# A change to a kernel

A Trainium2 kernel in raw Bass. Each change is traced through the code before it is run; then its result is given, and at the end why.

## The inputs

From the reference program:

~~~python
kernel_name = 'mk_audio_tower_d1_tok_aud1d512_r4_2ed2b3'
~~~

The reference program's inputs, by name, type and shape:

~~~text
x: float32 [64, 5000]
L0_tok_weight: float32 [16, 5000, 128]
L0_tok_bias: float32 [16, 128]
L0_tok_mask: float32 [5000, 128]
L0_attn_W_dq: float32 [128, 64]
L0_attn_W_uq: float32 [64, 128]
L0_attn_W_qr: float32 [64, 16]
L0_attn_W_dkv: float32 [128, 85]
L0_attn_W_ukv: float32 [85, 256]
L0_attn_W_kr: float32 [128, 16]
L0_attn_W_o: float32 [128, 128]
L0_attn_q_ln_g: float32 [64]
L0_attn_q_ln_b: float32 [64]
L0_attn_kv_ln_g: float32 [85]
L0_attn_kv_ln_b: float32 [85]
L0_ffn_gate_w: float32 [64, 128]
L0_ffn_w1: float32 [64, 128, 64]
L0_ffn_w3: float32 [64, 128, 64]
L0_ffn_w2: float32 [64, 64, 128]
L0_ffn_sw1: float32 [128, 128]
L0_ffn_sw3: float32 [128, 128]
L0_ffn_sw2: float32 [128, 128]
~~~

## The kernel

This version passes the check below. Parts that the changes do not touch are left out, as marked.

~~~python
import math
from contextlib import ExitStack
from itertools import islice
import numpy as np
import concourse.bass as bass
from concourse import mybir
ALU = mybir.AluOpType
ACT = mybir.ActivationFunctionType
AX = mybir.AxisListType
F32 = mybir.dt.float32
BF16 = mybir.dt.bfloat16
U32 = mybir.dt.uint32
# ... lines 13 to 15 left out
NCH = 2 * B * (S // 2) // P
GC = G // P
GREM = G - GC * P
UC = GC // 3
UNITS = 6
RING = 2 * UNITS
NH, DH, R = 8, 16, 2
DK = DH + R
QP, KVP, RD = D // 2, 2 * D // 3, D // 8
E, H = 64, 64
SLOTS, SLOTS2 = 64, 32
NCH1 = 5
DIRECT = NCH - 2
ROWS = (E * SLOTS, E * SLOTS2)
PAIRS = E // 2
PG = 4
# ... lines 32 to 37 stand in the diff
POOL_SHARE = (3, 3)
VECTOR_SHARE = (2, 1, 1, 1, 1)
EPS = 1e-5
NEG = -3.0e38
SCALE = 1.0 / math.sqrt(DK)
FAR = 100000.0
C_ID, C_IOTA, C_COS, C_SIN, C_PAR, C_W = 0, 128, 192, 208, 224, 226
C_QKV = 2 * P
M_BEFORE, M_UPTO, M_SAME, M_W = 0, P, 2 * P, 3 * P
def EXPERTS(g):
    slots = SLOTS if g < GROUPS1 else SLOTS2
    count = PG * P // slots
    return (g if g < GROUPS1 else g - GROUPS1) * count, count, slots
def X_BANK(i):
    return (0, 3, 4, 6, 0)[i]
# ... lines 53 to 65 stand in the diff
    return HELD + (2, 2, 4)[t]
def QUARTER(t, n):
    edges = (0, HELD, SPLIT(t), 10, UC)
    return edges[n], edges[n + 1]
def MID_TILE(g):
    return g % 2 + (0 if g < GROUPS1 else 2)
def shape_constants():
    c = np.zeros((P, C_W), np.float32)
    c[:, C_ID:C_ID + P] = np.eye(P)
    c[:, C_IOTA:C_IOTA + E] = np.arange(E)
    c[:, C_COS:C_COS + S] = np.cos(np.arange(S))
    c[:, C_SIN:C_SIN + S] = np.sin(np.arange(S))
    c[:, C_PAR:C_PAR + 2] = np.arange(P)[:, None] // SLOTS == np.arange(2)[None]
# ... lines 79 to 86 left out
def tower_kernel(nc, x, tok_w, tok_b, tok_mask, W_dq, W_uq, W_qr, W_dkv, W_ukv, W_kr, W_o,
                 q_ln_g, q_ln_b, kv_ln_g, kv_ln_b, gate_w, w1, w3, w2, sw1, sw3, sw2, consts, masks, out):
    with ExitStack() as ctx:
# ... lines 90 to 93 left out
        xs_dram, ys_dram = ([nc.dram_tensor(f"expert_{name}_{r + 1}", (ROWS[r], D), F32, kind="Internal").ap()
# ... lines 95 to 145 left out
        g_idx = sb("gather_index", [P, NCH, 2], U32)
# ... lines 147 to 149 left out
        xs = ring_view(0, sum(ROWS) * D // P).rearrange("p (i d) -> p i d", d=D)
        ys = ring_view(6144, sum(ROWS) * D // P).rearrange("p (i d) -> p i d", d=D)
        yg = ring_view(12288, 2 * NCH * D).rearrange("p (i d) -> p i d", d=D)
# ... lines 153 to 189 left out
        s_xs = [sem(f"xs_in{i}") for i in range(GROUPS // 2)]
# ... lines 191 to 200 left out
        s_xn, s_xnT, s_xnTs, s_proj = sem("xn"), sem("xn_transposed"), sem("xnT_copied"), sem("projected")
        s_qkn, s_qkT, s_qkTs, s_qkv, s_kv = (sem("qk_normed"), sem("qk_transposed"), sem("qkT_copied"), sem("qkv"),
                                             sem("qkv_copied"))
        s_prod, s_v = sem("keys_times_query"), sem("values")
        s_sc, s_p, s_o, s_oT, s_oTs, s_att = (sem("scores"), sem("probs"), sem("heads"), sem("o_transposed"),
                                              sem("oT_copied"), sem("attended"))
        s_xf, s_xfT, s_xfTs, s_gate = sem("xf"), sem("xf_transposed"), sem("xfT_copied"), sem("gate_logits")
        s_sel, s_rank, s_slot, s_scat = (sem("selected"), sem("ranked"), sem("slots"),
                                                  [sem("scattered_1"), sem("scattered_2")])
        s_top, s_exp, s_gidx = sem("top2"), sem("top2_exp"), sem("gather_slots")
        s_sh1, s_ssil, s_shs, s_sh2, s_shared = (sem("shared_up"), sem("shared_silu"), sem("shared_mid"),
                                                 sem("shared_down"), sem("shared_added"))
        s_t1, s_xsT, s_m1, s_sil, s_hm, s_t2, s_hT, s_m2, s_ys = (
            sem("xs_transposed"), sem("xsT_copied"), sem("up"), sem("silu"), sem("mid"), sem("mid_transposed"),
            sem("midT_copied"), sem("down"), sem("y_copied"))
        s_hmz = sem("mid_zeroed")
        s_yout = [sem("y_out_1"), sem("y_out_2")]
        s_yg = [sem(f"y_gathered{j}") for j in range(NCH)]
# ... lines 219 to 235 left out
        def _(sp):
# ... lines 237 to 273 left out
            def load_slots(r, i):
                t = 8 * i - (PG * GROUPS1 if r else 0)
                sp.dma_start(xs[:, 8 * i:8 * i + 8, :],
                             xs_dram[r][P * t:P * (t + 8), :].rearrange("(i p) d -> p i d", p=P)).then_inc(s_xs[i], 16)
            def store_group(g):
                r, t = (0, PG * g) if g < GROUPS1 else (1, PG * (g - GROUPS1))
                sp.wait_ge(s_ys, g + 1)
                sp.dma_start(ys_dram[r][P * t:P * (t + PG), :].rearrange("(i p) d -> p i d", p=P),
                             ys[:, PG * g:PG * g + PG, :]).then_inc(s_yout[r], 16)
            sp.wait_ge(s_tok, 3 * (NCH - 1))
            sp.wait_ge(s_scat[0], 16 * 2 * NCH1)
            for i in range(GROUPS1 // 2):
# ... lines 286 to 291 left out
            for g in range(GROUPS1):
                store_group(g)
            sp.wait_ge(s_scat[1], 16 * 2 * (NCH - NCH1))
            for i in range(GROUPS1 // 2, GROUPS // 2):
                load_slots(1, i)
            for g in range(GROUPS1, GROUPS):
# ... lines 298 to 307 left out
            with sp.If(full == 1):
                sp.wait_ge(s_yout[0], 16 * GROUPS1)
# ... lines 310 to 315 left out
        def _(pool):
# ... lines 317 to 336 left out
            def root_qk(j):
                root(s_var_qk, j + 1, 1, 3, s_rstd_qk)
            def root_h2(j):
                root(s_var_h2, j + 1, 3, 4, s_rstd_h2)
            def scatter(j):
                if j == 0:
                    pool.wait_ge(s_zero[0], 32)
                if j == NCH1:
                    pool.wait_ge(s_zero[1], 16)
                pool.wait_ge(s_slot, j + 1)
                for k in range(2):
                    pool.indirect_dma_start(
                        out=xs_dram[j // NCH1], out_offset=bass.IndirectOffsetOnAxis(ap=s_idx[:, j, k:k + 1], axis=0),
                        in_=xf[:, j, :], in_offset=None, bounds_check=ROWS[j // NCH1] - 1, oob_is_err=False).then_inc(s_scat[j // NCH1], 16)
            for c in range(NCH):
# ... lines 352 to 355 left out
                if b >= 0:
                    root_qk(b)
                mask_pieces(POOL_SHARE[1])
                if c >= 1:
                    root_h(c - 1)
                if d >= 0:
                    scatter(d)
            def mid(g):
                pool.wait_ge(s_sil, g + 1)
                if g >= 2:
                    pool.wait_ge(s_t2, g - 1)
                pool.tensor_tensor(hm[g % 2].rearrange("p i (a h) -> p i a h", a=2),
                                   sil[g % 2].rearrange("p i (a h) -> p i a h", a=1).to_broadcast([P, PG, 2, H]),
                                   gt[g % 2].rearrange("p i (a h) -> p i a h", a=2), ALU.mult).then_inc(s_hm, 1)
            pool.wait_ge(s_held, 4)
            pool.wait_ge(s_masked, 6)
# ... lines 372 to 383 stand in the diff
            root_h2(NCH - 2)
            mid(4)
# ... lines 386 to 403 stand in the diff
            def hold_mask(t):
                act.wait_ge(s_mask[t], 16)
                act.copy(bank[MASK_BANK(t)][:], mask[:, t * UC * D:(t * UC + HELD) * D]).then_inc(s_held, 1)
            hold_mask(0)
            hold_mask(1)
            for i in range(5):
                act.wait_ge(s_xTp, i + 1)
                w = min(8, GC - 8 * i) * B
                act.copy(xT[:, 512 * i:512 * i + w], bank[X_BANK(i)][:, 0:w]).then_inc(s_xTs, 1)
            act.wait_ge(s_onesx, 1)
            act.copy(xrem[0:GREM, :], bank[X_BANK(4)][0:GREM, 448:512]).then_inc(s_xTs, 1)
            hold_mask(2)
# ... lines 416 to 428 left out
            def norm_h(j):
                act.wait_ge(s_rstd_h, j + 1)
                if j >= 1:
                    act.wait_ge(s_qkT, j)
                norm(xn, hres[:, j, :], 0).then_inc(s_xn, 1)
            def norm_xf(j):
                act.wait_ge(s_rstd_h2, j + 1)
                norm(xf[:, j, :], hres[:, j, :], 1).then_inc(s_xf, 1)
            def copy_xnT(j):
                act.wait_ge(s_xnT, j + 1)
                act.copy(xnT[:], bank[3][:, 0:P]).then_inc(s_xnTs, 1)
# ... lines 440 to 464 left out
            def copy_oT(j):
                act.wait_ge(s_oT, j + 1)
                act.copy(oT[:], bank[A_BANK(j)][:, 0:P]).then_inc(s_oTs, 1)
            def copy_xfT(j):
                act.wait_ge(s_xfT, j + 1)
                act.copy(xfT[:, P * j:P * j + P], bank[A_BANK(j)][:, 256:384]).then_inc(s_xfTs, 1)
            for c in range(NCH):
# ... lines 472 to 480 left out
                if c == 2:
                    act.wait_ge(s_wTp, 1)
                    act.copy(woT[:], bank[6][:, 0:D]).then_inc(s_wT, 1)
                    act.copy(gwT[:], bank[6][:, D:D + E]).then_inc(s_wT, 1)
                if a >= 0:
                    keep_h(a)
                if d >= 0:
                    copy_oT(d)
                if b >= 0:
                    copy_xnT(b)
                if d >= 0:
                    norm_xf(d)
# ... lines 493 to 500 stand in the diff
                if g >= 2:
                    act.wait_ge(s_m1, g - 1)
                act.copy(xsT[g % 2], bank[T_BANK(g)][:]).then_inc(s_xsT, 1)
            def silu(g):
                act.wait_ge(s_m1, g + 1)
                if g >= 2:
                    act.wait_ge(s_hm, g - 1)
                both = bank[U_BANK(g)][:].rearrange("p (i f) -> p i f", f=2 * H)
                if g < GROUPS1:
                    for par in range(2):
                        act.activation(gt[g % 2][:, :, H * par:H * par + H], both[:, :, H:2 * H], ACT.Identity,
                                       scale=cst[:, C_PAR + par:C_PAR + par + 1])
                act.activation(sil[g % 2], both[:, :, 0:H], ACT.Silu).then_inc(s_sil, 1)
            def copy_midT(g):
                act.wait_ge(s_t2, g + 1)
                if g >= 2:
                    act.wait_ge(s_m2, g - 1)
                act.copy(hT[g % 2], bank[M_BANK(g)][:]).then_inc(s_hT, 1)
            def copy_y(g):
                act.wait_ge(s_m2, g + 1)
                act.copy(ys[:, PG * g:PG * g + PG, :], bank[Y_BANK(g)][:].rearrange("p (i d) -> p i d", d=D)).then_inc(s_ys, 1)
            def silu_shared(i):
                act.wait_ge(s_sh1, i + 1)
                if i == 1:
                    act.wait_ge(s_shs, 1)
                act.activation(ssil, bank[1][:], ACT.Silu).then_inc(s_ssil, 1)
            def score_exp(first, last):
                act.wait_ge(s_top, last)
# ... lines 529 to 589 stand in the diff
                if g < GROUPS:
                    silu(g)
                if g + 2 < GROUPS:
                    copy_xsT(g + 2)
                if GROUPS1 < g <= GROUPS:
# ... lines 595 to 600 stand in the diff
            with act.If(full == 1):
                with act.Fori(0, PAIRS) as i:
                    for j in range(NCH):
                        act.wait_ge(s_f1, i * NCH + (j + 1))
                        act.activation(f_sil, bank[0][:, 0:4 * H].rearrange("p (a f) -> p a f", a=2)[:, :, 0:H],
                                       ACT.Silu).then_inc(s_fsil, 1)
                        act.wait_ge(s_ft, i * NCH + (j + 1))
                        act.copy(f_midT, bank[1][:, 0:P]).then_inc(s_fT, 1)
        @block.tensor
        def _(pe):
            pe.wait_ge(s_cst, 16)
            pe.wait_ge(s_x, 16)
# ... lines 613 to 620 left out
            def sum_genes(j, n):
# ... lines 622 to 626 left out
                elif n % 4 == 2:
# ... lines 628 to 643 left out
            def turn_xn(j):
                pe.wait_ge(s_xn, j + 1)
                if j >= 1:
                    pe.wait_ge(s_kv, 2 * j)
                if 1 <= j <= DIRECT:
                    pe.wait_ge(s_prod, j)
                pe.transpose(bank[3][:, 0:P], xn, ident).then_inc(s_xnT, 1)
            def project(j):
                pe.wait_ge(s_xnTs, j + 1)
                pe.matmul(bank[3][:, C_QKV:C_QKV + QP + KVP], xnT[:], wproj[:], start=True, stop=True).then_inc(s_proj, 1)
            def turn_qk(j):
                pe.wait_ge(s_qkn, j + 1)
                pe.transpose(bank[3][0:QP, 0:P], qkn[:, 0:QP], ident)
                pe.transpose(bank[3][0:KVP, P:2 * P], qkn[:, QP:], ident).then_inc(s_qkT, 1)
            def qkv(j):
# ... lines 659 to 667 left out
                                  start=True, stop=True)
                for par in range(2):
                    for hf in range(2):
                        last = pe.matmul(bank[3][64 * hf:64 * hf + 64, D * par:D * par + D],
                                         ckvT[0:KVP, 64 * par:64 * par + 64], wukv[0:KVP, 0:D], start=True, stop=True)
                last.then_inc(s_qkv, 1)
            def values(j):
                pe.wait_ge(s_kv, 2 * j + 1)
                for par in range(2):
                    for hf in range(2):
                        last = pe.matmul(bank[3][64 * hf:64 * hf + 64, D * par:D * par + D],
                                         ckvT[0:KVP, 64 * par:64 * par + 64], wukv[0:KVP, D:2 * D], start=True, stop=True)
                last.then_inc(s_v, 1)
            def turn_o(j):
                pe.wait_ge(s_o, j + 1)
                if 1 <= j < NCH - 1:
                    pe.wait_ge(s_slot, j)
                pe.transpose(bank[A_BANK(j)][:, 0:P], o[:], ident).then_inc(s_oT, 1)
            def attend(j):
                pe.wait_ge(s_oTs, j + 1)
                pe.matmul(bank[A_BANK(j)][:, P:P + D], oT[:], woT[:], start=True, stop=True).then_inc(s_att, 1)
            def turn_xf(j):
                pe.wait_ge(s_xf, j + 1)
                pe.transpose(bank[A_BANK(j)][:, 256:384], xf[:, j, :], ident).then_inc(s_xfT, 1)
            def gate(j):
                pe.wait_ge(s_xfTs, j + 1)
                pe.matmul(bank[A_BANK(j)][:, 384:384 + E], xfT[:, P * j:P * j + P], gwT[:], start=True, stop=True).then_inc(s_gate, 1)
            def rank_tokens(j):
                pe.wait_ge(s_sel, j + 1)
                pe.wait_ge(s_top, j + 1)
                first = 0 if j < NCH1 else NCH1
                last = pe.matmul(bank[A_BANK(j)][:, 448:448 + E], ltri[:], msel[:, j], start=True, stop=(j == first))
                for i in range(first, j):
                    last = pe.matmul(bank[A_BANK(j)][:, 448:448 + E], ones[:], msel[:, i], start=False, stop=(i == j - 1))
                last.then_inc(s_rank, 1)
            for c in range(NCH):
# ... lines 704 to 716 left out
                if project_b:
                    turn_xn(b)
                sum_genes(c, 0)
                if attend_d:
                    attend(d)
                if project_b:
                    project(b)
                for n in range(1, 4):
                    sum_genes(c, n)
                if attend_d:
                    turn_xf(d)
                if project_b:
                    turn_qk(b)
                sum_genes(c, 4)
                if attend_d:
                    gate(d)
                if project_b:
                    qkv(b)
                if attend_d:
                    rank_tokens(d)
                sum_genes(c, 5)
                if project_b:
# ... lines 739 to 744 stand in the diff
                if g >= 1:
                    pe.wait_ge(s_xsT, g if g <= GROUPS1 else g - 1)
                for i in range(PG):
                    last = pe.transpose(bank[T_BANK(g)][:, i * P:(i + 1) * P], xs[:, PG * g + i, :], ident)
                last.then_inc(s_t1, 1)
            def up(g):
                first, count, slots = EXPERTS(g)
                pe.wait_ge(s_xsT, g + 1)
# ... lines 753 to 760 stand in the diff
                    last = pe.matmul(bank[U_BANK(g)][row:row + slots, tile * P:(tile + 1) * P],
                                     xsT[g % 2][:, l * slots:(l + 1) * slots],
                                     w13[:, first + l].rearrange("p a h -> p (a h)"), start=True, stop=True)
                last.then_inc(s_m1, 1)
            def turn_mid(g):
                pe.wait_ge(s_hm, g + 1)
                if g >= 1:
                    pe.wait_ge(s_hT, g if g <= GROUPS1 else g - 1)
                if g == GROUPS1:
                    pe.wait_ge(s_kv, 2 * NCH)
                for i in range(PG):
                    last = pe.transpose(bank[M_BANK(g)][:, i * P:(i + 1) * P], hm[MID_TILE(g)][:, i, :], ident)
                last.then_inc(s_t2, 1)
            def down(g):
                first, count, slots = EXPERTS(g)
                pe.wait_ge(s_hT, g + 1)
# ... lines 777 to 783 stand in the diff
                    pe.wait_ge(s_flag, 1)
                for n in range(count // 2):
                    row, tile = 2 * n * slots % P, 2 * n * slots // P
                    last = pe.matmul(bank[Y_BANK(g)][row:row + 2 * slots, tile * D:(tile + 1) * D],
                                     hT[g % 2][:, 2 * n * slots:2 * (n + 1) * slots], w2p[:, first // 2 + n, :],
                                     start=True, stop=True)
                last.then_inc(s_m2, 1)
# ... lines 791 to 868 stand in the diff
            last.then_inc(s_total, 1)
            turn_xs(GROUPS1)
            turn_xs(GROUPS1 + 1)
            for g in range(GROUPS1, GROUPS + 2):
                if g < GROUPS:
                    up(g)
                if GROUPS1 < g <= GROUPS:
                    turn_mid(g - 1)
                if g >= GROUPS1 + 2:
# ... lines 878 to 883 stand in the diff
                pe.wait_ge(s_ys, GROUPS)
                for j in range(NCH):
                    if j >= 1:
                        pe.wait_ge(s_fgate, j)
                    for i in range(NCH):
                        m = M_UPTO if i < j else M_SAME if i == j else M_BEFORE
                        last = pe.matmul(bank[6][:, 0:E], m_bf[:, m:m + P], sel_bf[:, i, :], start=(i == 0), stop=(i == NCH - 1))
                    last.then_inc(s_fpos, 1)
                with pe.Fori(0, PAIRS) as i:
                    for j in range(NCH):
                        pe.wait_ge(s_facc, i * NCH + (j + 1))
                        pe.matmul(bank[0][:, 0:4 * H], xfT[:, P * j:P * j + P],
                                  w13[:].rearrange("p e a h -> p (e a h)")[:, bass.ds(i * (4 * H), 4 * H)],
# ... lines 897 to 900 left out
                        pe.matmul(bank[2][:, 0:D], f_midT, w2p[:].rearrange("p i d -> p (i d)")[:, bass.ds(i * D, D)],
                                  start=True, stop=True).then_inc(s_f2, 1)
        @block.vector
        def _(dve):
# ... lines 905 to 935 left out
            def mask_pieces(n):
                for j, t, held in islice(pieces, n):
# ... lines 938 to 945 left out
                    elif j == 0:
# ... lines 947 to 972 left out
                    main, turned = query, query_rope
                else:
                    main, turned = qcat[:, :, 0:DH], qcat[:, :, DH:DK]
                mark(dve.tensor_tensor(pr[:, :, :, 0:DH], keys[:, :, :, 0:DH], over_keys(main, n), ALU.mult))
                dve.tensor_tensor(pr[:, :, :, DH:DK], keys[:, :, :, DH:DK], over_keys(turned, n), ALU.mult).then_inc(s_prod, 1)
                dve.wait_ge(s_prod, j + 1)
                marked()
                then(dve.tensor_reduce(raw(j), prod[:, 0:n * f].rearrange("p (s d) -> p s d", d=DK), AX.X, ALU.add))
                then(dve.memset(raw(j)[0:64, (n - 1) * NH:n * NH], NEG))
            def less_max(j):
                n = 2 * j + 2
                sv = raw(j).rearrange("p (s h) -> p s h", h=NH)
# ... lines 985 to 991 stand in the diff
                pv = raw(j).rearrange("p (s h) -> p s h", h=NH)
                mark(dve.tensor_reduce(mx[:, 1, :], pv.rearrange("p s h -> p h s"), AX.X, ALU.add))
                pr = prod[:, 0:n * D].rearrange("p (f d) -> p f d", d=DH)
# ... lines 995 to 1003 stand in the diff
                aggregate(0, 1, s_var_h)
            def stats_qk(j):
                dve.wait_ge(s_proj, j + 1)
                mark(dve.bn_stats(stats[:, 1, :], bank[3][:, C_QKV:C_QKV + QP]))
                mark(dve.bn_stats(stats[:, 2, :], bank[3][:, C_QKV + QP:C_QKV + QP + KVP]))
                marked()
                aggregate(1, 3, s_var_qk)
            def norm_qk(j):
                dve.wait_ge(s_rstd_qk, j + 1)
                norm(qkn[:, 0:QP], bank[3][:, C_QKV:C_QKV + QP], 1)
                norm(qkn[:, QP:], bank[3][:, C_QKV + QP:C_QKV + QP + KVP], 2).then_inc(s_qkn, 1)
            def add_attended(j):
                dve.wait_ge(s_att, j + 1)
                then(dve.tensor_tensor(hres[:, j, :], hres[:, j, :], bank[A_BANK(j)][:, P:P + D], ALU.add))
                then(dve.bn_stats(stats[:, 3, :], hres[:, j, :]))
                aggregate(3, 4, s_var_h2)
            def choose(j):
                dve.wait_ge(s_gate, j + 1)
                logits = bank[A_BANK(j)][:, 384:384 + E]
                then(dve.max(top[:, j, :], logits))
                dve.tensor_scalar(msel[:, j], logits, top[:, j, 1:2], None, ALU.is_ge).then_inc(s_sel, 1)
                dve.max_index(topi[:, j, :], top[:, j, :], logits).then_inc(s_top, 1)
            def place(j):
                dve.wait_ge(s_rank, j + 1)
                dve.wait_ge(s_top, j + 1)
                for k in range(2):
                    mark(dve.scalar_tensor_tensor(rjunk[:, k], iota, topi[:, j, k:k + 1], bank[A_BANK(j)][:, 448:448 + E],
                                                  ALU.is_equal, ALU.mult, accum_out=rank[:, k:k + 1]))
                marked()
                slots = float(SLOTS if j < NCH1 else SLOTS2)
                for k in range(2):
                    mark(dve.tensor_scalar(slot[:, j, k:k + 1], topi[:, j, k:k + 1], slots, rank[:, k:k + 1], ALU.mult, ALU.add))
                mark(dve.tensor_scalar(far(j), rank[:], slots, FAR, ALU.is_ge, ALU.mult))
                marked()
                dve.tensor_tensor(s_idx[:, j, :], slot[:, j, :], far(j), ALU.add).then_inc(s_slot, 1)
            def gather_slots(r, first, last):
                dve.tensor_scalar(g_idx[:, first:last], slot[:, first:last], float(ROWS[r] - 1), None, ALU.min).then_inc(s_gidx, 1)
            mask_pieces(LEAD)
            for c in range(NCH):
                a, b, d = c - 1, c - 2, c - 3
                mask_pieces(VECTOR_SHARE[0])
                if d >= 0:
                    add_attended(d)
                if b >= 0:
                    stats_qk(b)
                if c == 1:
                    turn_rope()
                mask_pieces(VECTOR_SHARE[1])
                if b >= 0:
                    norm_qk(b)
                mask_pieces(VECTOR_SHARE[2])
                if d >= 0:
                    choose(d)
                mask_pieces(VECTOR_SHARE[3])
                if d >= 0:
                    place(d)
                if a >= 0:
                    stats_h(a)
                if b >= 0:
                    scores(b)
# ... lines 1064 to 1070 stand in the diff
                    dve.wait_ge(s_mrem, 16)
                    dve.tensor_tensor(wrem[0:GREM], wrem[0:GREM],
                                      mrem[0:GREM, :].rearrange("p (a n) -> p a n", a=1).to_broadcast([GREM, S, D]),
                                      ALU.mult).then_inc(s_remm, 1)
            def shared_mid(i):
                dve.wait_ge(s_ssil, i + 1)
                dve.tensor_tensor(shs, ssil, bank[5][:], ALU.mult).then_inc(s_shs, 1)
            def add_shared(i):
                dve.wait_ge(s_sh2, i + 1)
                hv = hres[:, 4 * i:4 * i + 4, :].rearrange("p j d -> p (j d)")
                dve.tensor_tensor(hv, hv, bank[7][:], ALU.add).then_inc(s_shared, 1)
            def mid(g):
                slots = EXPERTS(g)[2]
                dve.wait_ge(s_sil, g + 1)
                dve.wait_ge(s_t2, g - 1)
                for r in range(P // slots):
                    rows, half = slice(slots * r, slots * (r + 1)), r % 2 * H
                    last = dve.tensor_tensor(hm[MID_TILE(g)][rows, :, half:half + H], sil[g % 2][rows],
                                             bank[U_BANK(g)][rows].rearrange("p (i f) -> p i f", f=2 * H)[:, :, H:2 * H], ALU.mult)
                last.then_inc(s_hm, 1)
            def weights(first, last):
                n = slice(first, last)
                dve.wait_ge(s_exp, 1 if first == 0 else 2)
                then(dve.tensor_scalar(ew[:, 1, n], ew[:, 0, n], 1.0, None, ALU.add))
                then(dve.reciprocal(ew[:, 2, n], ew[:, 1, n]))
                then(dve.scalar_tensor_tensor(ew[:, 0, n, 0], ew[:, 2, n, 0], 1e-20, ew[:, 2, n, 1], ALU.add, ALU.add))
                then(dve.reciprocal(ew[:, 0, n, 1], ew[:, 0, n, 0]))
                for i in range(2):
                    mark(dve.scalar_tensor_tensor(wts[:, n, i], ew[:, 2, n, i], ROUTE_SCALE, ew[:, 0, n, 1], ALU.mult, ALU.mult))
# ... lines 1100 to 1139 stand in the diff
            marked()
            then(dve.scalar_tensor_tensor(flag[:, 0:1], flag[:, 1:2], float(SLOTS // SLOTS2), flag[:, 0:1], ALU.mult, ALU.max))
# ... lines 1142 to 1153 stand in the diff
                dve.wait_ge(s_fm, 16)
                mark(dve.tensor_copy(m_bf, m_in))
                for j in range(NCH):
                    then(dve.tensor_scalar(pick, iota, topi[:, j, 0:1], None, ALU.is_equal))
                    dve.scalar_tensor_tensor(sel_bf[:, j, :], iota, topi[:, j, 1:2], pick, ALU.is_equal, ALU.add).then_inc(s_fsel, 1)
                    dve.wait_ge(s_fsel, j + 1)
                for j in range(NCH):
                    if j >= 1:
                        dve.wait_ge(s_fgate, j)
                    then(dve.scalar_tensor_tensor(pick, iota, topi[:, j, 0:1], wts[:, j, 0:1].to_broadcast([P, E]),
                                                  ALU.is_equal, ALU.mult))
                    mark(dve.scalar_tensor_tensor(gates[:, j, :], iota, topi[:, j, 1:2], wts[:, j, 1:2].to_broadcast([P, E]),
                                                  ALU.is_equal, ALU.mult))
# ... lines 1167 to 1173 left out
                with dve.Fori(0, PAIRS) as i:
                    for j in range(NCH):
# ... lines 1176 to 1180 left out
                        gj = gates[:, j, bass.ds(i * 2, 2)].rearrange("p (a b) -> p a b", b=1)
# ... lines 1182 to 1210 left out
~~~

## The check

Each version is built for the chip and then run in the instruction-level simulator with its race detector on. The run must end, and the outputs must be finite and agree with the reference within bounds. A version can fail by a data race, a semaphore race, a deadlock, NaN or inf, wrong values, a read of memory that it has not written, or a refusal by the build. The simulator fills memory that was never written with NaN and refuses most reads of bytes that still belong to an earlier tile.

## Change 1, to the kernel above

~~~diff
--- before.py
+++ after.py
@@ -32,6 +32,7 @@
 GROUPS1, GROUPS = ROWS[0] // (PG * P), sum(ROWS) // (PG * P)
 ROUTE_SCALE = 2.5
 CAP = 256
+GATHERED_EARLY = 3
 WREM = 16
 LEAD = 3
 HELD = 4
@@ -53,13 +54,13 @@
 def T_BANK(g):
     return 2 if g < GROUPS1 else (0, 2)[g % 2]
 def U_BANK(g):
-    return (1, 5)[g % 2]
+    return 1 if g < GROUPS1 else (1, 5)[g % 2]
 def M_BANK(g):
     return 4 if g < GROUPS1 else (3, 4)[g % 2]
 def Y_BANK(g):
     return 7 if g < GROUPS1 else (7, 6)[g % 2]
 def A_BANK(j):
-    return 0 if j == NCH - 2 else 6
+    return {NCH - 2: 0, NCH - 1: 5}.get(j, 6)
 def MASK_BANK(t):
     return (5, 7, 2)[t]
 def SPLIT(t):
@@ -372,12 +373,11 @@
             pool.wait_ge(s_pmask, UNITS * NCH)
             for i in range(2):
                 pool.memset(hm[2 + i], 0.0).then_inc(s_hmz, 1)
+            root_qk(NCH - 2)
             root_h(NCH - 1)
-            root_qk(NCH - 2)
+            root_qk(NCH - 1)
+            mid(0)
             root_h2(NCH - 3)
-            mid(0)
-            root_qk(NCH - 1)
-            scatter(NCH - 3)
             mid(1)
             mid(2)
             mid(3)
@@ -386,18 +386,27 @@
             mid(5)
             mid(6)
             root_h2(NCH - 1)
+            scatter(NCH - 3)
             mid(7)
             scatter(NCH - 2)
             scatter(NCH - 1)
-            for r in range(2):
-                pool.wait_ge(s_gidx, r + 1)
-                pool.wait_ge(s_yout[r], 16 * (GROUPS1 if r == 0 else GROUPS - GROUPS1))
-                for j in range(NCH1) if r == 0 else range(NCH1, NCH):
-                    for k in range(2):
-                        pool.indirect_dma_start(
-                            out=yg[:, 2 * j + k, :], out_offset=None, in_=ys_dram[r],
-                            in_offset=bass.IndirectOffsetOnAxis(ap=g_idx[:, j, k:k + 1], axis=0),
-                            bounds_check=ROWS[r] - 1, oob_is_err=False).then_inc(s_yg[j], 16)
+            def gather(j):
+                r = j // NCH1
+                for k in range(2):
+                    pool.indirect_dma_start(
+                        out=yg[:, 2 * j + k, :], out_offset=None, in_=ys_dram[r],
+                        in_offset=bass.IndirectOffsetOnAxis(ap=g_idx[:, j, k:k + 1], axis=0),
+                        bounds_check=ROWS[r] - 1, oob_is_err=False).then_inc(s_yg[j], 16)
+            pool.wait_ge(s_gidx, 2)
+            pool.wait_ge(s_yout[0], 16 * GROUPS1)
+            for j in range(GATHERED_EARLY):
+                gather(j)
+            pool.wait_ge(s_ys, GROUPS)
+            for j in range(GATHERED_EARLY, NCH1):
+                gather(j)
+            pool.wait_ge(s_yout[1], 16 * (GROUPS - GROUPS1))
+            for j in range(NCH1, NCH):
+                gather(j)
         @block.scalar
         def _(act):
             act.dma_start(cst[:], consts).then_inc(s_cst, 16)
@@ -493,8 +502,12 @@
                     copy_xfT(d)
                 if b >= 0:
                     copy_qkv(b)
+                if c == NCH - 1:
+                    norm_h(a)
+                    copy_xnT(a)
+                if b >= 0:
                     probs(b)
-                if a >= 0:
+                if 0 <= a < NCH - 2:
                     norm_h(a)
             def copy_xsT(g):
                 act.wait_ge(s_t1, g + 1)
@@ -529,61 +542,59 @@
                 act.activation(ew[:, 0, first:last], top[:, first:last, 0:2], ACT.Exp, scale=-1.0).then_inc(s_exp, 1)
             j, k, l = NCH - 3, NCH - 2, NCH - 1
             keep_h(l)
-            copy_xnT(k)
-            copy_oT(j)
             score_exp(0, NCH1)
-            norm_xf(j)
             turned_qk(k)
-            copy_xfT(j)
             norm_h(l)
             copy_xsT(0)
             heads_k(k)
+            copy_oT(j)
             heads_v(k)
             copy_xsT(1)
             copy_xnT(l)
             silu(0)
             copy_xsT(2)
+            silu(1)
             probs(k)
-            copy_midT(0)
             copy_xsT(3)
             turned_qk(l)
-            silu(1)
+            norm_xf(j)
+            copy_midT(0)
+            copy_xfT(j)
             heads_k(l)
             heads_v(l)
+            copy_y(0)
+            copy_midT(1)
+            copy_oT(k)
             silu(2)
-            copy_oT(k)
-            copy_midT(1)
-            copy_y(0)
             copy_xsT(4)
             silu(3)
+            copy_y(1)
             copy_midT(2)
-            copy_y(1)
             copy_xsT(5)
             probs(l)
+            silu(4)
+            copy_y(2)
+            copy_midT(3)
             norm_xf(k)
-            copy_midT(3)
-            copy_y(2)
             copy_xsT(6)
+            silu(5)
             copy_xfT(k)
-            silu(4)
+            copy_y(3)
             copy_midT(4)
-            copy_y(3)
             copy_xsT(7)
-            silu(5)
+            silu(6)
+            copy_y(4)
             copy_midT(5)
-            copy_y(4)
-            silu(6)
             copy_oT(l)
+            silu(7)
+            copy_y(5)
             copy_midT(6)
-            copy_y(5)
             norm_xf(l)
             copy_xfT(l)
-            silu(7)
+            copy_y(6)
             copy_midT(7)
-            copy_y(6)
             copy_y(7)
             silu_shared(0)
-            silu_shared(1)
             copy_xsT(GROUPS1)
             copy_xsT(GROUPS1 + 1)
             for g in range(GROUPS1, GROUPS + 2):
@@ -595,6 +606,7 @@
                     copy_midT(g - 1)
                 if g >= GROUPS1 + 2:
                     copy_y(g - 2)
+            silu_shared(1)
             score_exp(NCH1, NCH)
             act.wait_ge(s_flag, 1)
             full = act.value_load(flag_i[0:1, 0:1], min_val=0, max_val=1)
@@ -739,6 +751,10 @@
                     values(b)
                 for n in range(6, 12):
                     sum_genes(c, n)
+                    if c == NCH - 1 and n == 10:
+                        turn_xn(c - 1)
+                if c == NCH - 1:
+                    project(c - 1)
             def turn_xs(g):
                 if g % 2 == 0:
                     pe.wait_ge(s_xs[g // 2], 16)
@@ -753,8 +769,10 @@
                 if g == 0:
                     pe.wait_ge(s_w13, 32)
                 if g == GROUPS1:
-                    pe.wait_ge(s_shs, 2)
-                if g >= 2:
+                    pe.wait_ge(s_shs, 1)
+                if 1 <= g < GROUPS1:
+                    pe.wait_ge(s_sil, g)
+                elif g >= 2:
                     pe.wait_ge(s_hm, g - 1)
                 for l in range(count):
                     row, tile = l * slots % P, l * slots // P
@@ -777,7 +795,7 @@
                 if g == 0:
                     pe.wait_ge(s_w2, 16 * 4)
                 if g == GROUPS1:
-                    pe.wait_ge(s_shared, 2)
+                    pe.wait_ge(s_shared, 1)
                 if g >= 1:
                     pe.wait_ge(s_ys, g if g <= GROUPS1 else g - 1)
                 if g == GROUPS1 + 1:
@@ -791,78 +809,74 @@
             def shared(i):
                 if i == 0:
                     pe.wait_ge(s_sw, 48)
-                    pe.wait_ge(s_ys, GROUPS1)
+                    pe.wait_ge(s_slot, NCH)
                 else:
-                    pe.wait_ge(s_shs, 1)
-                    pe.wait_ge(s_shared, 1)
+                    pe.wait_ge(s_hm, GROUPS)
                 for a in range(2):
                     last = pe.matmul(bank[(1, 5)[a]][:], sw13[:, a, :], xfT[:, 512 * i:512 * i + 512], start=True, stop=True)
                 last.then_inc(s_sh1, 1)
                 pe.wait_ge(s_shs, i + 1)
+                pe.wait_ge(s_ys, GROUPS1 if i == 0 else GROUPS - 1)
                 for c in range(4):
                     last = pe.matmul(bank[7][:, c * D:(c + 1) * D], shs[:, c * P:(c + 1) * P], sw2s, start=True, stop=True)
                 last.then_inc(s_sh2, 1)
             j, k, l = NCH - 3, NCH - 2, NCH - 1
-            turn_xn(k)
-            project(k)
+            turn_qk(k)
+            qkv(k)
+            turn_xs(0)
             turn_o(j)
-            attend(j)
-            turn_qk(k)
-            turn_xf(j)
-            turn_xs(0)
-            gate(j)
-            qkv(k)
-            rank_tokens(j)
             values(k)
             turn_xs(1)
+            attend(j)
             turn_xn(l)
             up(0)
             project(l)
             turn_xs(2)
             up(1)
-            turn_mid(0)
             turn_xs(3)
             turn_qk(l)
+            turn_mid(0)
+            qkv(l)
+            turn_xf(j)
+            down(0)
+            values(l)
+            turn_mid(1)
+            gate(j)
             up(2)
-            qkv(l)
-            turn_mid(1)
-            values(l)
-            down(0)
             turn_xs(4)
             turn_o(k)
+            down(1)
+            attend(k)
             up(3)
-            attend(k)
             turn_mid(2)
-            down(1)
             turn_xs(5)
+            rank_tokens(j)
             up(4)
+            down(2)
             turn_mid(3)
-            down(2)
             turn_xs(6)
             turn_xf(k)
             up(5)
             gate(k)
+            down(3)
             turn_mid(4)
-            down(3)
             turn_xs(7)
             up(6)
+            down(4)
             turn_mid(5)
-            down(4)
             turn_o(l)
+            up(7)
             attend(l)
             rank_tokens(k)
-            up(7)
+            down(5)
             turn_mid(6)
-            down(5)
             turn_xf(l)
+            down(6)
             gate(l)
             turn_mid(7)
-            down(6)
             rank_tokens(l)
             down(7)
             shared(0)
-            shared(1)
-            pe.wait_ge(s_slot, NCH)
             for r, js in enumerate((range(NCH1), range(NCH1, NCH))):
                 for j in js:
                     last = pe.matmul(bank[6][:, E * r:E * r + E], ones[:], msel[:, j], start=(j == js[0]), stop=(j == js[-1]))
@@ -878,6 +892,7 @@
                     down(g - 2)
                 if g + 2 < GROUPS:
                     turn_xs(g + 2)
+            shared(1)
             full = pe.value_load(flag_i[0:1, 0:1], min_val=0, max_val=1)
             with pe.If(full == 1):
                 pe.wait_ge(s_fsel, NCH)
@@ -985,7 +1000,7 @@
                 then(dve.tensor_reduce(mx[:, 0, :], sv.rearrange("p s h -> p h s"), AX.X, ALU.max))
                 dve.tensor_tensor(sc[:, 0:n * NH].rearrange("p (s h) -> p s h", h=NH), sv,
                                   mx[:, 0:1, :].to_broadcast([P, n, NH]), ALU.subtract).then_inc(s_sc, 1)
-            def heads(j):
+            def weigh_values(j):
                 n = 2 * j + 2
                 dve.wait_ge(s_p, j + 1)
                 dve.wait_ge(s_kv, 2 * j + 2)
@@ -995,9 +1010,14 @@
                 then(dve.tensor_tensor(pr, vcat[:, 0:n, :].rearrange("p s (h d) -> p (s h) d", d=DH),
                                        raw(j).rearrange("p (f a) -> p f a", a=1).to_broadcast([P, n * NH, DH]), ALU.mult))
                 mark(dve.reciprocal(mx[:, 2, :], mx[:, 1, :]))
+            def sum_heads(j):
+                n = 2 * j + 2
                 then(dve.tensor_reduce(o_raw(j), prod[:, 0:n * D].rearrange("p (s f) -> p f s", f=D), AX.X, ALU.add))
                 dve.tensor_tensor(o[:].rearrange("p (h d) -> p h d", d=DH), o_raw(j).rearrange("p (h d) -> p h d", d=DH),
                                   mx[:, 2, :].rearrange("p (h a) -> p h a", a=1).to_broadcast([P, NH, DH]), ALU.mult).then_inc(s_o, 1)
+            def heads(j):
+                weigh_values(j)
+                sum_heads(j)
             def stats_h(j):
                 dve.wait_ge(s_hres, j + 1)
                 then(dve.bn_stats(stats[:, 0, :], hres[:, j, :]))
@@ -1064,7 +1084,7 @@
                 mask_pieces(VECTOR_SHARE[4])
                 if b >= 0:
                     less_max(b)
-                if b >= 0:
+                if b >= 0 and c < NCH - 1:
                     heads(b)
                 if c == 0:
                     dve.wait_ge(s_rem, 32)
@@ -1100,40 +1120,38 @@
                 marked()
             def combine(j):
                 dve.wait_ge(s_yg[j], 32)
-                if j == 0:
-                    dve.wait_ge(s_shared, 2)
+                dve.wait_ge(s_shared, j // 4 + 1)
                 then(dve.scalar_tensor_tensor(fin[:, j, :], yg[:, 2 * j, :], wts[:, j, 0:1], hres[:, j, :], ALU.mult, ALU.add))
                 dve.scalar_tensor_tensor(fin[:, j, :], yg[:, 2 * j + 1, :], wts[:, j, 1:2], fin[:, j, :],
                                          ALU.mult, ALU.add).then_inc(s_fin, 1)
             j, k, l = NCH - 3, NCH - 2, NCH - 1
-            dve.wait_ge(s_xn, l)
+            stats_qk(k)
+            weigh_values(j)
+            norm_qk(k)
             stats_h(l)
-            stats_qk(k)
-            add_attended(j)
-            norm_qk(k)
-            gather_slots(0, 0, NCH1)
-            weights(0, NCH1)
-            choose(j)
+            sum_heads(j)
             scores(k)
             less_max(k)
             stats_qk(l)
-            place(j)
+            add_attended(j)
             norm_qk(l)
             heads(k)
             scores(l)
             less_max(l)
+            choose(j)
             add_attended(k)
             heads(l)
+            place(j)
             choose(k)
+            add_attended(l)
             place(k)
-            add_attended(l)
+            gather_slots(0, 0, NCH1)
             choose(l)
+            weights(0, NCH1)
             place(l)
             gather_slots(1, NCH1, NCH)
             shared_mid(0)
             add_shared(0)
-            shared_mid(1)
-            add_shared(1)
             dve.wait_ge(s_total, 1)
             for r in range(2):
                 mark(dve.tensor_reduce(flag[:, r:r + 1], bank[6][:, E * r:E * r + E], AX.X, ALU.max))
@@ -1142,12 +1160,14 @@
             dve.tensor_scalar(flag_i[:], flag[:, 0:1], float(SLOTS), None, ALU.is_gt).then_inc(s_flag, 1)
             dve.wait_ge(s_hmz, 2)
             dve.wait_ge(s_hm, GROUPS1)
-            combine(0)
             for g in range(GROUPS1, GROUPS):
                 mid(g)
-                combine(1 + g - GROUPS1)
+                if g - GROUPS1 < GATHERED_EARLY:
+                    combine(g - GROUPS1)
+            shared_mid(1)
+            add_shared(1)
             weights(NCH1, NCH)
-            for j in range(NCH1, NCH):
+            for j in range(GATHERED_EARLY, NCH):
                 combine(j)
             full = dve.value_load(flag_i[0:1, 0:1], min_val=0, max_val=1)
             with dve.If(full == 1):
~~~

### Trace

1. The diff in order.
   - Constant `GATHERED_EARLY = 3`.
   - `U_BANK` becomes 1 for g < GROUPS1; `A_BANK(NCH-1)` becomes bank 5.
   - Pool tail: `root_qk`, `root_h`, `root_h2`, `mid`, `scatter` reordered (s_rstd_*, s_hm, s_scat); the gathers are split, with waits on s_gidx, s_yout and s_ys.
   - Activation: `norm_h`/`copy_xnT` of NCH-2 move into the last loop trip; the tail is reordered; `silu_shared(1)` moves behind the second groups.
   - Tensor: `turn_xn`/`project` of NCH-2 move into the last trip; `up`, `down` and `shared` get other waits; the tail is reordered.
   - Vector: `heads` is split into `weigh_values` and `sum_heads`; the tail is reordered; `combine` waits on s_shared by j // 4.

2. Sizes. `P = 128`, `EXPERTS` gives `PG * P // slots`, ROWS = (64·64, 64·32) = (4096, 2048), so GROUPS1 = 8 and GROUPS = 12. In `act.copy(xT[:, 512 * i:512 * i + w]`, w = min(8, …)·B fits 512 columns with B = 64. S = 16 follows from C_COS = 192 and C_SIN = 208, so NCH = 2·64·8/128 = 8, with j, k, l = 5, 6, 7. The symbolic relations below hold for any such NCH.

3. `U_BANK` fixed at 1. Can up(1) overwrite up(0)'s result before it is read? `up` has `if 1 <= g < GROUPS1: pe.wait_ge(s_sil, g)`. silu(0) reads bank 1 into gt, then into sil, and the increment rides on the second read. The Trainium skill's PSUM page states that ScalarE's queue is strict FIFO. Up(1) needs s_sil 1, up(7) needs 7. Up(8) has s_shs 1, which follows silu_shared(0), queued after silu(7); up(9) to bank 5 comes behind that same wait. Up(10) needs s_hm 9, that is mid(8) finished with bank 1. Closed.

4. Bank 5 for chunk 7. Does shared(0), which writes bank 5, meet place(7) reading the ranks there? `pe.wait_ge(s_slot, NCH)` asks for 8, and the eighth increment is on place(7)'s last instruction, behind its `marked()`. That orders it.

5. Last loop trip, c = 7, b = 5. `turn_xn(6)` at n == 10 waits s_xn 7, s_kv 12, s_prod 6.
   - s_xn 7: `norm_h(6)` on Activation follows `copy_qkv(5)` and waits s_rstd_h 7, which comes from the pool's root_h(6) after the Vector engine's stats_h(6), issued in that trip before scores(5).
   - s_kv 12: copy_qkv(5), also earlier on Activation.
   - s_prod 6: scores(5), in that trip, which does not need project(6).
   
   `copy_xnT(6)` then releases project(6), and probs(5) comes behind. No cycle here.

6. Start of the tail. Vector: stats_qk(6) after project(6); weigh_values(5) after probs(5); norm_qk(6) after the pool's root_qk(6), now first in its tail; stats_h(7) after keep_h(7); sum_heads(5). Tensor: turn_qk(6), qkv(6), turn_xs(0), turn_o(5). The last has j = 5, so `if 1 <= j < NCH - 1: pe.wait_ge(s_slot, j)` asks for 5. Place ran in the loop for d = 0 to 4, five increments. It passes.

7. `weigh_values` leaves its products in `prod` and the reciprocal in `mx[:, 2, :]` until sum_heads(5). Does anything between write them? The printed norm_qk writes qkn, stats_h writes stats; neither names prod or mx. Scores(6), which writes prod, is queued after sum_heads(5). The helper bodies of mark/then are left out; nothing printed shows a conflict.

8. Next: turn_o(6). What does its wait need? The function is not in the diff:
   `pe.wait_ge(s_o, j + 1)`
   `if 1 <= j < NCH - 1:`
   `pe.wait_ge(s_slot, j)`.
   With j = 6, 1 <= 6 < 7 holds, so s_slot must reach 6. Five increments exist after the loop, and the sixth comes only from place(5), by `.then_inc(s_slot, 1)`.

9. What does place(5) need? `dve.wait_ge(s_rank, j + 1)` asks for s_rank 6. `s_rank` rises by `last.then_inc(s_rank, 1)` in `rank_tokens`, on the Tensor queue. The loop calls rank_tokens(d) for d = 0 to 4, so five. The sixth is rank_tokens(5), the tail's `rank_tokens(j)`.

10. Where is it queued? The new Tensor tail reads: `turn_xs(4)`, `turn_o(k)`, `down(1)`, `attend(k)`, `up(3)`, `turn_mid(2)`, `turn_xs(5)`, `rank_tokens(j)`. So rank_tokens(5) stands after turn_o(6). In the passing order `rank_tokens(j)` stood right after `qkv(k)`, well before `turn_o(k)`.

11. Could the Tensor engine pass the wait? The Trainium skill's TensorE page says that only LDWEIGHTS is pulled ahead, while matmuls stay in program order. The wait is its own instruction before the transpose, and rank_tokens(5)'s matmuls lie behind it. Could another place call lift s_slot? place(6) and place(7) come after place(5) on the Vector queue, and the printed increments show no other source. The cycle is turn_o(6) → s_slot 6 → place(5) → s_rank 6 → rank_tokens(5) → behind turn_o(6).

12. Does something upstream stop it differently? Up to turn_o(6) the Tensor queue needs project(7), up(0) to up(2), turn_mid(0), turn_mid(1) and down(0). These rest on silu(0), silu(1), the pool's mid(0) and mid(1), and root_h2(5) after add_attended(5), which sits before scores(7) on Vector. All are queued before the engines' own blocking points: Activation would block at `copy_oT(k)`, Vector at `place(j)`. Bank 6 stays with chunk 5 and bank 0 is free after keep_h(7), so no conflict appears on the way.

13. The remaining places, briefly. Early gathers read ys_dram[0] after s_yout[0] = 128 and write yg, a ring range starting at 12288, past ys (6144 + 6144). `combine(j)` for j < 3 waits s_shared 1, and for j ≥ 4 asks 2, with add_shared(1) queued before. shared(1) waits s_hm 12 before rewriting banks 1 and 5, and s_ys 11 before bank 7, whose last group, g = 10, is then copied. These are reached only after the blocked point.

14. Weighing: the cycle in step 11 involves fixed queue orders and does not depend on timing, while no earlier race was found. The forecast is a deadlock, with the Tensor engine held in turn_o(NCH-2) on s_slot at 5 of 6.

Verdict before the run: it deadlocks (chance of passing: 3 in 100).

### Result

The version deadlocked.

~~~text
DeadlockException: Deadlock detected!
simulate(): machine quiescent with 13 timeline(s) still parked — deadlock:
  Core 0: DVE waits for PE, PE waits for DVE.
  The program has branches, so an instruction said to be still to come may never run.
  Core 0: DVE is stuck at I-3248 (TensorTensor, kernel.py:1037): attended (Sem171) is 6 and must be >= 7. PE I-2139 (Matmult, kernel.py:700) would add 1, but comes 6 instructions after I-2131, where PE is stuck; 1 more instruction would add to it.
  Core 0: PE is stuck at I-2131 (Matmult, kernel.py:697): slots (Sem178) is 5 and must be >= 6. DVE I-3274 (TensorTensor, kernel.py:1058) would add 1, but comes 17 instructions after I-3248, where DVE is stuck; 2 more instructions would add to it.
  Co
~~~

## Trying a fix

Step 11 found it: PE 697 is `turn_o(6)` with s_slot 5 of 6. DVE 1037 is `add_attended(6)`, s_att 6 of 7, so `place(5)` is behind `attend(6)` too. A repair must drop the stale wait: chunk 6 uses bank 0, not bank 6. The message is cut.

~~~diff
--- before.py
+++ after.py
@@ -693,5 +693,5 @@
             def turn_o(j):
                 pe.wait_ge(s_o, j + 1)
-                if 1 <= j < NCH - 1:
+                if 1 <= j < NCH - 2:
                     pe.wait_ge(s_slot, j)
                 pe.transpose(bank[A_BANK(j)][:, 0:P], o[:], ident).then_inc(s_oT, 1)
~~~

`turn_o(6)` then needs only s_o 7. Its bank 0 is free, since `heads(6)` follows `probs(6)`, queued behind `keep_h(7)`; bank 6 is next written by anything but chunk 5 after `shared(0)` waits for s_slot 8. Walking the four queues onward gives `attend(6)`, `rank_tokens(5)`, `place(5)` and the later groups with no new cycle. The risk is a fault hidden until now, above all the early gathers into `yg`, whose ring neighbours are left out. Passing is likely. Chance of passing: 84 in 100.

The patched version passed the check.

The run confirms that no cycle or reported race is left in the simulator; the patched version was not run on a chip. The patch cures the fault and gives up no order that chunk 6 needs. "A repair must drop the stale wait" is too strong: `rank_tokens(j)` ahead of `turn_o(k)`, with `place(j)` ahead of `add_attended(k)`, would also break the cycle, untried. That bank 0 is free after `keep_h(7)` guesses at left-out lines.

## Why change 1 failed

Rule, from the code and the message: an engine queue passes a wait only when the increments that it asks for can come without anything queued behind it, neither directly nor through another engine. Here the sixth `s_slot` increment is on the Vector queue, but it needs `attend(k)` and `rank_tokens(j)`, which stand behind the wait on the Tensor queue. Before the change, `rank_tokens(j)` preceded `turn_o(k)` and `place(j)` preceded `add_attended(k)`, so the needless wait was always met. Chunk 7, now in bank 5, does not rely on it either. A chip would hang too; the Trainium skill lists unsatisfiable semaphore waits as a cause of hangs.

The trace in hindsight. The forecast was right, and the cause with it. Steps 8 to 11 decided it. Step 12 is false in "Vector at `place(j)`": the Vector tail has `add_attended(k)` and `heads(l)` ahead of `place(j)`, and the message shows DVE waiting for s_att, so it stops at `add_attended(k)`. The cycle of step 11 through `rank_tokens(j)` exists, but the shorter one through `attend(k)` is met first and was not named. Step 11 is also wrong that the wait is its own instruction: the message puts PE at a Matmult, the transpose itself, with the slots condition on it; the order it argues from still holds. Step 1 is inexact in saying that `norm_h` of NCH-2 moves into the last trip: the old loop's `if a >= 0` already ran it there, and the change only puts it ahead of `probs(b)`, while `copy_xnT` does move in from the tail. Step 3 is inexact in saying that the increment rides on the second read: for these groups `silu` reads the bank twice into `gt` and then once into `sil`, and the increment is on that third read. The `copy_qkv` counts in step 5 and the `keep_h` bank in step 12 rest on left-out lines. The patched version passed, so the later places that step 13 went through briefly hid no second fault that the check finds.

To carry over. When a change reorders hand-written queues across engines, take every wait inside the moved helpers, including unchanged conditional ones such as `s_slot` in `turn_o`, and check that its increment does not depend on anything queued behind that wait. When a change moves a chunk to another bank or another place in the queue, ask also whether the wait still guards anything.
